# A change to a kernel

A Trainium2 kernel in Tile for eight cores. Each change is traced through the code before it is run; then its result is given, and at the end why.

## The inputs

From the reference program:

~~~python
kernel_name = 'mk_vit_tower_d1_tok_img768_r4_6ebbcb'
~~~

The reference program's inputs, by name, type and shape, before any split over the cores:

~~~text
x: bfloat16 [32, 3, 96, 96]
L0_tok_W: bfloat16 [192, 768]
L0_tok_b: bfloat16 [192]
L0_attn_w_norm1: bfloat16 [192]
L0_attn_W_in: bfloat16 [384, 192]
L0_attn_W_gate: bfloat16 [384, 192]
L0_attn_W_xproj: bfloat16 [128, 384]
L0_attn_W_dt: bfloat16 [384, 96]
L0_attn_b_dt: bfloat16 [384]
L0_attn_A_log: bfloat16 [384, 16]
L0_attn_D_skip: bfloat16 [384]
L0_attn_W_out: bfloat16 [192, 384]
L0_attn_w_ffn_norm: bfloat16 [192]
L0_attn_W_up: bfloat16 [512, 192]
L0_attn_W_gate_ffn: bfloat16 [512, 192]
L0_attn_W_down: bfloat16 [192, 512]
L0_ffn_scale: bfloat16 [192]
L0_ffn_gate_w: bfloat16 [16, 192]
L0_ffn_gate_b: bfloat16 [16]
L0_ffn_w1: bfloat16 [16, 192, 384]
L0_ffn_b1: bfloat16 [16, 384]
L0_ffn_w2: bfloat16 [16, 192, 192]
L0_ffn_b2: bfloat16 [16, 192]
~~~

## The kernel

This version passes the check below. Lines that stand in the diff are not repeated here, as marked.

~~~python
# ... lines 1 to 3 stand in the diff
from concourse.kernels.custom_comms.mesh import tile_mesh_allgather_device
BF = mybir.dt.bfloat16
# ... lines 6 to 15 stand in the diff
    nc = tc.nc
    ins = {k: v[tuple(slice(None) for _ in v.shape)] for k, v in ins.items()}
    outs = [v[tuple(slice(None) for _ in v.shape)] for v in outs]
    act = nc.scalar.activation
    vec = nc.vector
# ... lines 21 to 62 stand in the diff
        nc.sync.dma_start(out=wfn[:], in_=ins["L0_attn_w_ffn_norm"].rearrange("(j p) -> p j", p=96))
        scl = S([96, 2], BF, "scl")
        nc.sync.dma_start(out=scl[:], in_=ins["L0_ffn_scale"].rearrange("(j p) -> p j", p=96))
        gw = S([16, 192], BF, "gw")
        nc.sync.dma_start(out=gw[:], in_=ins["L0_ffn_gate_w"])
        b2 = S([16, 192], BF, "b2")
# ... lines 69 to 105 stand in the diff
        xp = S([72, 2, 6, 128], BF, "xp")
        for hf in range(2):
            pv = xp[:, hf].rearrange("q w (y x) -> q w y x", x=16)
            sv = xv[:, hf * 8:(hf + 1) * 8].rearrange("q y w x -> q w y x")
            vec.tensor_copy(pv, sv)
        for hf in range(2):
            pb = bank(BF)
# ... lines 113 to 118 stand in the diff
                for j in range(2):
# ... lines 120 to 134 stand in the diff
        h32 = S([96, 2 * NT], F32, "h32")
        vec.tensor_copy(hb[:], hps[0:96, 0:288])
        act(h32[:], hps[0:96, 0:288], F.Copy)
# ... lines 138 to 144 stand in the diff
        def rsqrt(out, ps, scale, bias, nm):
            l = S([96, NT], F32, nm)
            act(l[:], ps[0:96, 0:NT], F.Ln, scale=scale, bias=bias[0:96, :])
            act(out, l[:], F.Exp, scale=-0.5)
# ... lines 149 to 282 stand in the diff
        x1 = S([96, 2 * NT], F32, "x1")
        vec.tensor_tensor(x1[:], ops[0:96, 0:288], u32[:], A.add)
        hx1 = S([96, 2 * NT], F32, "hx1")
# ... lines 286 to 291 stand in the diff
        nc.scalar.preload_act_table(F.Silu)
        hf_ = S([96, 2 * NT], BF, "hf_")
# ... lines 294 to 300 stand in the diff
            for (ps, w) in ((gb, wgfT), (ub, wupT)):
                for i in range(2):
                    m0 = (half * 2 + i) * 128
                    for k in range(2):
# ... lines 305 to 324 stand in the diff
        ru2 = S([96, NT], F32, "ru2")
        rsqrt(ru2[:], v2, 1.0 / 192, eps_ln, "ln5")
        nc.scalar.preload_act_table(F.Silu)
        tT = S([98, 2, NT], BF, "tT")
        gp.memset(tT[96:98, 1, :], 1.0)
        for j in range(2):
            sl = slice(j * NT, (j + 1) * NT)
            vec.scalar_tensor_tensor(tT[0:96, j, :], hc2[:, sl], scl[:, j:j + 1], rt[:], A.mult, A.mult)
# ... lines 333 to 345 stand in the diff
        dd = S([72, 2, 16], F32, "dd")
        vec.tensor_tensor(dd[:], lg[:], m8[:, :, 0:1].to_broadcast([72, 2, 16]), A.subtract)
        th = S([72, 2, 16], F32, "th")
        act(th[:], dd[:], F.Tanh, scale=0.5)
        mk = S([72, 2, 16], F32, "mk")
        vec.tensor_tensor(mk[:], lg[:], m8[:, :, 3:4].to_broadcast([72, 2, 16]), A.is_ge)
        nu = S([72, 2, 16], F32, "nu")
        vec.scalar_tensor_tensor(nu[:], th[:], 1.0, mk[:], A.add, A.mult)
        de = S([72, 2, 16], F32, "de")
        vec.tensor_scalar(de[:], th[:], -1.0, 1.0, A.mult, A.add)
        vec.reciprocal(de[:], de[:])
        vec.tensor_tensor(nu[:], nu[:], de[:], A.mult)
        sm = S([72, 2], F32, "sm")
        vec.reduce_sum(sm[:], nu[:], axis=mybir.AxisListType.X)
        vec.reciprocal(sm[:], sm[:])
        wra = S([72, 2, 2, 16], BF, "wra")
# ... lines 362 to 408 stand in the diff
                o = hf * 192 + j * 96
                tr(op[0:72, o:o + 96], fin[:, j, hf:NT:2], ident[0:96, 0:96])
        mine = S([72, 384], BF, "mine")
        vec.tensor_copy(mine[:], op[0:72, 0:384])
        every = S([72, 8, 384], BF, "every")
        tile_mesh_allgather_device(tc, every[:], mine[:], "R p f -> S p R f", replica_groups=[list(range(8))])
        nc.sync.dma_start(
            out=outs[0].rearrange("b n h -> (b n h)").rearrange("(r p f) -> p r f", r=8, p=72),
            in_=every[:],
        )
~~~

## The check

Each version is built for the chip and then run in the instruction-level simulator with its race detector on. The run must end, and the outputs must be finite and agree with the reference within bounds. A version can fail by a data race, a semaphore race, a deadlock, NaN or inf, wrong values, a read of memory that it has not written, or a refusal by the build. The simulator fills memory that was never written with NaN and refuses most reads of bytes that still belong to an earlier tile. Tile gives a tile its slot at its first write; tiles of one tag take their slots in the order in which the code first writes them, while other ready work may be reordered; a deadlock over slots is found when the kernel is built.

## Change 1, to the kernel above

~~~diff
--- before.py
+++ after.py
@@ -1,3 +1,5 @@
+from contextlib import ExitStack
+import math
 from concourse import mybir
 import concourse.bass as bass
 from concourse.masks import make_identity
@@ -6,10 +8,14 @@
 F32 = mybir.dt.float32
 A = mybir.AluOpType
 F = mybir.ActivationFunctionType
+E = mybir.EngineType
 NT = 144
-SQ = 4
+SPLIT = ((0, 4), (4, 6), (10, 6))
 ALPHA = 1.702
+CL = 7.0 * ALPHA
+SMAX = CL / (1.0 + math.exp(-CL))
 LNEXP = "natural_log_exp_and_others"
+KK = (96, 98)
 def input_shard_spec():
     return {"x": (("core_a", "core_b", "hbm"), None, None, None)}
 def kernel(tc, ins, outs):
@@ -21,42 +27,48 @@
     gp = nc.gpsimd
     mm = nc.tensor.matmul
     tr = nc.tensor.transpose
-    from contextlib import ExitStack
     with ExitStack() as st:
         cp = st.enter_context(tc.sbuf_pool(name="const", bufs=1))
-        pp = st.enter_context(tc.psum_pool(name="ps", bufs=8))
+        pp = st.enter_context(tc.psum_pool(name="ps", bufs=1))
+        st.enter_context(tc.manual_schedule(engines={E.Activation, E.PE}))
         def S(shape, dt, name):
             return cp.tile(shape, dt, name=name)
-        def bank(dt=F32):
-            return pp.tile([128, 512 if dt == F32 else 1024], dt, name="bk", tag="bk")
+        nbk = [0]
+        def bank(dt=F32, tag="bk", bufs=5):
+            nbk[0] += 1
+            return pp.tile([128, 512 if dt == F32 else 1024], dt, name=f"{tag}{nbk[0]}", tag=tag, bufs=bufs)
         x_sb = S([72, 1536], BF, "x_sb")
         nc.sync.dma_start(out=x_sb[:], in_=ins["x"].rearrange("b c (hp py) w -> (b c hp) (py w)", py=16))
         wt_sb = S([96, 2, 768], BF, "wt_sb")
         nc.scalar.dma_start(out=wt_sb[:], in_=ins["L0_tok_W"].rearrange("(j p) d -> p j d", p=96))
-        brow = S([1, 192], BF, "brow")
-        nc.sync.dma_start(out=brow[:], in_=ins["L0_tok_b"].unsqueeze(0))
-        bdt = S([1, 384], BF, "bdt")
-        nc.sync.dma_start(out=bdt[:], in_=ins["L0_attn_b_dt"].unsqueeze(0))
+        brow = S([128, 192], BF, "brow")
+        bdt = S([128, 384], BF, "bdt")
+        junk = S([128, 256], BF, "junk")
+        vec.memset(junk[:].bitcast(F32), 0.0)
+        vec.memset(brow[:].bitcast(F32), 0.0)
+        vec.memset(bdt[:].bitcast(F32), 0.0)
+        nc.sync.dma_start(out=brow[0:1, :], in_=ins["L0_tok_b"].unsqueeze(0))
+        wga = S([128, 3, 192], BF, "wga")
+        nc.sync.dma_start(out=wga[:], in_=ins["L0_attn_W_gate"].rearrange("(j p) d -> p j d", p=128))
         win = S([128, 3, 192], BF, "win")
         nc.sync.dma_start(out=win[:], in_=ins["L0_attn_W_in"].rearrange("(j p) d -> p j d", p=128))
-        wga = S([128, 3, 192], BF, "wga")
-        nc.scalar.dma_start(out=wga[:], in_=ins["L0_attn_W_gate"].rearrange("(j p) d -> p j d", p=128))
+        wdt = S([128, 3, 96], BF, "wdt")
+        nc.sync.dma_start(out=wdt[:], in_=ins["L0_attn_W_dt"].rearrange("(j p) d -> p j d", p=128))
+        wx = S([128, 384], BF, "wx")
+        nc.sync.dma_start(out=wx[:], in_=ins["L0_attn_W_xproj"])
         wn1 = S([96, 2], BF, "wn1")
         nc.sync.dma_start(out=wn1[:], in_=ins["L0_attn_w_norm1"].rearrange("(j p) -> p j", p=96))
-        wx = S([128, 384], BF, "wx")
-        nc.sync.dma_start(out=wx[:], in_=ins["L0_attn_W_xproj"])
-        wdt = S([128, 3, 96], BF, "wdt")
-        nc.scalar.dma_start(out=wdt[:], in_=ins["L0_attn_W_dt"].rearrange("(j p) d -> p j d", p=128))
+        nc.sync.dma_start(out=bdt[0:1, :], in_=ins["L0_attn_b_dt"].unsqueeze(0))
         alog = S([128, 3, 16], BF, "alog")
         nc.sync.dma_start(out=alog[:], in_=ins["L0_attn_A_log"].rearrange("(j p) s -> p j s", p=128))
         dsk = S([128, 3], BF, "dsk")
         nc.sync.dma_start(out=dsk[:], in_=ins["L0_attn_D_skip"].rearrange("(j p) -> p j", p=128))
         wout = S([96, 2, 384], BF, "wout")
         nc.sync.dma_start(out=wout[:], in_=ins["L0_attn_W_out"].rearrange("(j p) d -> p j d", p=96))
+        wgf = S([128, 4, 192], BF, "wgf")
+        nc.sync.dma_start(out=wgf[:], in_=ins["L0_attn_W_gate_ffn"].rearrange("(j p) d -> p j d", p=128))
         wup = S([128, 4, 192], BF, "wup")
         nc.sync.dma_start(out=wup[:], in_=ins["L0_attn_W_up"].rearrange("(j p) d -> p j d", p=128))
-        wgf = S([128, 4, 192], BF, "wgf")
-        nc.sync.dma_start(out=wgf[:], in_=ins["L0_attn_W_gate_ffn"].rearrange("(j p) d -> p j d", p=128))
         wdn = S([96, 2, 512], BF, "wdn")
         nc.sync.dma_start(out=wdn[:], in_=ins["L0_attn_W_down"].rearrange("(j p) d -> p j d", p=96))
         wfn = S([96, 2], BF, "wfn")
@@ -69,37 +81,40 @@
         nc.sync.dma_start(out=b2[:], in_=ins["L0_ffn_b2"])
         ident = S([128, 128], BF, "ident")
         make_identity(nc, ident[:])
-        ones = S([96, 96], BF, "ones")
+        ones = S([128, NT], BF, "ones")
         vec.memset(ones[:], 1.0)
-        orow = S([1, NT], BF, "orow")
-        vec.memset(orow[:], 1.0)
-        eps_n1 = S([128, 1], F32, "eps_n1")
-        vec.memset(eps_n1[:], 1e-11)
-        eps_ln = S([128, 1], F32, "eps_ln")
-        vec.memset(eps_ln[:], 1e-5)
-        eps_f = S([128, 1], F32, "eps_f")
-        vec.memset(eps_f[:], 1e-6)
-        eps_t = S([128, 1], F32, "eps_t")
-        vec.memset(eps_t[:], 1e-10)
+        cst = S([128, 4], F32, "cst")
+        for i, v in enumerate((1e-11, 1e-5, 1e-6, 1e-10)):
+            vec.memset(cst[:, i:i + 1], v)
+        eps_n1, eps_ln, eps_f, eps_t = (cst[:, i:i + 1] for i in range(4))
+        bc = S([128, NT], BF, "bc")
+        vec.memset(bc[:].bitcast(F32), 0.0)
+        wT = S([128, NT], BF, "wT")
+        gp.memset(wT[:].bitcast(F32), 0.0)
+        repl = S([128, 16, 64], BF, "repl")
         gwT = S([98, 2, 16], BF, "gwT")
-        gp.memset(gwT[96:98, :, :], 0.0)
-        nc.sync.dma_start(out=gwT[96:97, 1, :], in_=ins["L0_ffn_gate_b"].unsqueeze(0))
         w1 = S([98, 2, 2, 3072], BF, "w1")
-        gp.memset(w1[96:98, 1, 0, :], 0.0)
-        gp.memset(w1[96:98, 1, 1, :], 1.0)
-        for gl in range(2):
-            nc.sync.dma_start(out=w1[96:97, 1, gl, :].rearrange("p (e f) -> p e f", e=16), in_=ins["L0_ffn_b1"][:, gl * 192:(gl + 1) * 192].unsqueeze(0))
-        for gl in range(2):
-            for kk in range(2):
-                nc.sync.dma_start(
-                    out=w1[0:96, kk, gl, :].rearrange("p (e f) -> p e f", e=16),
-                    in_=ins["L0_ffn_w1"][:, kk * 96:(kk + 1) * 96, gl * 192:(gl + 1) * 192].rearrange("e p f -> p e f"),
-                )
-        repl = S([32, 16, 64], BF, "repl")
-        gp.tensor_copy(repl[:], ident[0:32, 16:32].unsqueeze(2).to_broadcast([32, 16, 64]))
         w2 = S([128, 24, 192], BF, "w2")
-        nc.sync.dma_start(out=w2[:], in_=ins["L0_ffn_w2"].rearrange("e i h -> (e i) h").rearrange("(k p) h -> p k h", p=128))
+        def late_loads():
+            gp.memset(gwT[96:98, :, :], 0.0)
+            nc.sync.dma_start(out=gwT[96:97, 1, :], in_=ins["L0_ffn_gate_b"].unsqueeze(0))
+            gp.memset(w1[96:98, 1, 0, :].bitcast(F32), 0.0)
+            gp.memset(w1[96:98, 1, 1, :], 1.0)
+            for gl in range(2):
+                for kk in range(2):
+                    nc.sync.dma_start(
+                        out=w1[0:96, kk, gl, :].rearrange("p (e f) -> p e f", e=16),
+                        in_=ins["L0_ffn_w1"][:, kk * 96:(kk + 1) * 96, gl * 192:(gl + 1) * 192].rearrange("e p f -> p e f"),
+                    )
+                nc.sync.dma_start(out=w1[96:97, 1, gl, :].rearrange("p (e f) -> p e f", e=16), in_=ins["L0_ffn_b1"][:, gl * 192:(gl + 1) * 192].unsqueeze(0))
+            nc.sync.dma_start(out=w2[:], in_=ins["L0_ffn_w2"].rearrange("e i h -> (e i) h").rearrange("(k p) h -> p k h", p=128))
+            gp.tensor_copy(repl[:], ident[:, 16:32].unsqueeze(2).to_broadcast([128, 16, 64]))
+        dbank = pp.tile([128, 512], F32, name="dbank", tag="dum", bufs=1)
+        def warm(n, cols=256):
+            for _ in range(n):
+                mm(dbank[:, 0:cols], junk[:, 0:128], junk[:, 0:cols], start=True, stop=True)
         nc.scalar.preload_act_table_set(LNEXP)
+        warm(12)
         xT = S([128, 2, 432], BF, "xT")
         wtT = S([128, 2, 3, 192], BF, "wtT")
         xv = x_sb[:].rearrange("q (y w x) -> q y w x", y=16, w=6)
@@ -113,6 +128,7 @@
             for w in range(6):
                 tr(pb[:, w * 72:(w + 1) * 72], xp[:, hf, w, :], ident[0:72, 0:72])
             vec.tensor_copy(xT[:, hf, :], pb[:, 0:432])
+        warm(1)
         for hf in range(2):
             pb = bank(BF)
             for c in range(3):
@@ -120,15 +136,18 @@
                     o = c * 192 + j * 96
                     k0 = c * 256 + hf * 128
                     tr(pb[:, o:o + 96], wt_sb[:, j, k0:k0 + 128], ident[0:96, 0:96])
-            act(wtT[:, hf].rearrange("p c h -> p (c h)"), pb[:, 0:576], F.Copy)
+            if hf == 0:
+                act(wtT[:, hf].rearrange("p c h -> p (c h)"), pb[:, 0:576], F.Copy)
+            else:
+                vec.tensor_copy(wtT[:, hf].rearrange("p c h -> p (c h)"), pb[:, 0:576])
         hps = bank()
         for j in range(2):
-            o = hps[0:96, j * NT:(j + 1) * NT]
-            mm(o, brow[0:1, j * 96:(j + 1) * 96], orow[:], start=True, stop=False)
-            for hf in range(2):
-                xr = xT[:, hf, :].rearrange("p (v c q) -> p c q v", v=2, c=3)
+            mm(hps[0:96, j * NT:(j + 1) * NT], brow[:, j * 96:(j + 1) * 96], ones[:], start=(j == 0), stop=False, skip_group_check=True)
+        for hf in range(2):
+            xr = xT[:, hf, :].rearrange("p (v c q) -> p c q v", v=2, c=3)
+            for j in range(2):
                 for c in range(3):
-                    mm(o, wtT[:, hf, c, j * 96:(j + 1) * 96], xr[:, c], start=False, stop=(hf == 1 and c == 2))
+                    mm(hps[0:96, j * NT:(j + 1) * NT], wtT[:, hf, c, j * 96:(j + 1) * 96], xr[:, c], start=False, stop=(hf == 1 and c == 2), skip_group_check=True)
         def j2(t):
             return t.rearrange("p (j t) -> p j t", j=2)
         hb = S([96, 2 * NT], BF, "hb")
@@ -138,7 +157,7 @@
         def colsum(src):
             ps = bank()
             for j in range(2):
-                mm(ps[0:96, 0:NT], ones[:], src[:, j * NT:(j + 1) * NT], start=(j == 0), stop=(j == 1))
+                mm(ps[0:96, 0:NT], ones[0:96, 0:96], src[:, j * NT:(j + 1) * NT], start=(j == 0), stop=(j == 1))
             return ps
         def bc2(t):
             return t.unsqueeze(1).to_broadcast([96, 2, NT])
@@ -149,134 +168,185 @@
         def center(dst, src32, srcb):
             ps = colsum(srcb)
             vec.scalar_tensor_tensor(j2(dst), bc2(ps[0:96, 0:NT]), -1.0 / 192, j2(src32), A.mult, A.add)
-        hc = S([96, 2 * NT], F32, "hc")
-        center(hc[:], h32[:], hb[:])
-        sq = S([96, 2 * NT], BF, "sq")
-        act(sq[:], hc[:], F.Square)
-        vps = colsum(sq[:])
-        rn = S([96, NT], F32, "rn")
-        rsqrt(rn[:], vps, (1 + 1e-6) / 192, eps_n1, "ln1")
-        hn = S([96, 2 * NT], BF, "hn")
-        for j in range(2):
-            sl = slice(j * NT, (j + 1) * NT)
-            vec.scalar_tensor_tensor(hn[:, sl], hc[:, sl], wn1[:, j:j + 1], rn[:], A.mult, A.mult)
-        ru = S([96, NT], F32, "ru")
-        rsqrt(ru[:], vps, 1.0 / 192, eps_ln, "ln2")
-        u32 = S([96, 2 * NT], F32, "u32")
-        gp.tensor_tensor(j2(u32[:]), j2(hc[:]), bc2(ru[:]), A.mult)
-        def prepT(name, src, nj, pin, ncol, kt, dst_rows):
-            dst = S([dst_rows, ncol, nj * pin], BF, name)
+        def prepT(name, src, nj, pin, ncol, kt, rows):
+            dst = S([rows, ncol, nj * pin], BF, name)
             pb = bank(BF)
             for k in range(ncol):
                 for j in range(nj):
                     o = k * nj * pin + j * pin
                     tr(pb[0:kt, o:o + pin], src[:, j, k * kt:(k + 1) * kt], ident[0:pin, 0:pin])
             return dst, pb
-        wgaT, pb = prepT("wgaT", wga, 3, 128, 2, 96, 96)
-        vec.tensor_copy(wgaT[:].rearrange("p a b -> p (a b)"), pb[0:96, 0:768])
-        winT, pb = prepT("winT", win, 3, 128, 2, 96, 96)
-        act(winT[:].rearrange("p a b -> p (a b)"), pb[0:96, 0:768], F.Copy)
-        wdtT, pb = prepT("wdtT", wdt, 3, 128, 1, 96, 96)
-        vec.tensor_copy(wdtT[:, 0, :], pb[0:96, 0:384])
+        def flat(t):
+            return t.rearrange("p a b -> p (a b)")
+        wgaT, pbg = prepT("wgaT", wga, 3, 128, 2, 96, 96)
+        hc = S([96, 2 * NT], F32, "hc")
+        center(hc[:], h32[:], hb[:])
+        vec.tensor_copy(flat(wgaT[:]), pbg[0:96, 0:768])
+        winT, pbi = prepT("winT", win, 3, 128, 2, 96, 96)
+        sq = S([96, 2 * NT], BF, "sq")
+        act(sq[:], hc[:], F.Square)
+        vps = colsum(sq[:])
+        vec.tensor_copy(flat(winT[:]), pbi[0:96, 0:768])
+        rn = S([96, NT], F32, "rn")
+        rsqrt(rn[:], vps, (1 + 1e-6) / 192, eps_n1, "ln1")
+        ru = S([96, NT], F32, "ru")
+        rsqrt(ru[:], vps, 1.0 / 192, eps_ln, "ln2")
+        Am = S([128, 48], F32, "Am")
+        act(Am[:], flat(alog[:]), F.Exp)
+        nc.scalar.preload_act_table(F.Sigmoid)
+        hn = S([96, 2 * NT], BF, "hn")
+        for j in range(2):
+            sl = slice(j * NT, (j + 1) * NT)
+            vec.scalar_tensor_tensor(hn[:, sl], hc[:, sl], wn1[:, j:j + 1], rn[:], A.mult, A.mult)
+        u32 = S([96, 2 * NT], F32, "u32")
+        gp.tensor_tensor(j2(u32[:]), j2(hc[:]), bc2(ru[:]), A.mult)
+        wdtT, pbd = prepT("wdtT", wdt, 3, 128, 1, 96, 96)
+        vec.tensor_copy(wdtT[:, 0, :], pbd[0:96, 0:384])
         wxT = S([128, 3, 32], BF, "wxT")
-        pb = bank(BF)
+        pbx = bank(BF)
         for k in range(3):
-            tr(pb[:, k * 128:(k + 1) * 128], wx[:, k * 128:(k + 1) * 128], ident[:])
-        vec.tensor_copy(wxT[:], pb[:, 0:384].rearrange("p (k r) -> p k r", k=3)[:, :, 96:128])
+            tr(pbx[:, k * 128:(k + 1) * 128], wx[:, k * 128:(k + 1) * 128], ident[:])
+        vec.tensor_copy(wxT[:], pbx[:, 0:384].rearrange("p (k r) -> p k r", k=3)[:, :, 96:128])
         mT = S([128, 3, 384], BF, "mT")
-        for k in range(3):
-            pm = bank()
-            mm(pm[:, 0:384], wx[0:96, k * 128:(k + 1) * 128], wdtT[:, 0, :], start=True, stop=True)
-            act(mT[:, k, :], pm[:, 0:384], F.Copy)
-        Am = S([128, 48], F32, "Am")
-        act(Am[:], alog[:].rearrange("p j s -> p (j s)"), F.Exp)
-        vec.tensor_scalar(Am[:], Am[:], -1.0, None, A.mult)
         ddg = S([128, 3, 128], BF, "ddg")
         for j in range(3):
             gp.tensor_tensor(ddg[:, j, :], ident[:], dsk[:, j:j + 1].to_broadcast([128, 128]), A.mult)
+        late_loads()
+        vec.tensor_scalar(Am[:], Am[:], -1.0, None, A.mult)
         gps = bank()
         zps = bank()
+        warm(4)
         for (ps, w) in ((gps, wgaT), (zps, winT)):
             for j in range(3):
                 for k in range(2):
                     mm(ps[:, j * NT:(j + 1) * NT], w[:, k, j * 128:(j + 1) * 128], hn[:, k * NT:(k + 1) * NT], start=(k == 0), stop=(k == 1))
+        for k in range(3):
+            pm = bank(tag="aux", bufs=2)
+            mm(pm[:, 0:384], wx[0:96, k * 128:(k + 1) * 128], wdtT[:, 0, :], start=True, stop=True)
+            if k == 0:
+                act(mT[:, k, :], pm[:, 0:384], F.Copy)
+            else:
+                vec.tensor_copy(mT[:, k, :], pm[:, 0:384])
         sg = S([128, 432], F32, "sg")
         act(sg[:], gps[:, 0:432], F.Sigmoid)
         nc.scalar.preload_act_table_set(LNEXP)
         z = S([128, 432], BF, "z")
         vec.tensor_tensor(z[:], zps[:, 0:432], sg[:], A.mult)
-        xps = bank()
-        for k in range(3):
-            mm(xps[0:32, 0:NT], wxT[:, k, :], z[:, k * NT:(k + 1) * NT], start=(k == 0), stop=(k == 2))
-        bc = S([32, NT], BF, "bc")
-        vec.tensor_copy(bc[:], xps[0:32, 0:NT])
         dps = bank()
         for j in range(3):
-            o = dps[:, j * NT:(j + 1) * NT]
-            mm(o, bdt[0:1, j * 128:(j + 1) * 128], orow[:], start=True, stop=False)
+            mm(dps[:, j * NT:(j + 1) * NT], bdt[:, j * 128:(j + 1) * 128], ones[:], start=(j == 0), stop=False, skip_group_check=True)
+        warm(3)
+        for j in range(3):
             for k in range(3):
-                mm(o, mT[:, k, j * 128:(j + 1) * 128], z[:, k * NT:(k + 1) * NT], start=False, stop=(k == 2))
+                mm(dps[:, j * NT:(j + 1) * NT], mT[:, k, j * 128:(j + 1) * 128], z[:, k * NT:(k + 1) * NT], start=False, stop=(k == 2), skip_group_check=True)
+            if j == 0:
+                xps = bank()
+                for k in range(3):
+                    mm(xps[0:32, 0:NT], wxT[:, k, :], z[:, k * NT:(k + 1) * NT], start=(k == 0), stop=(k == 2))
         dmn = S([128, 432], F32, "dmn")
         del_ = S([128, 432], F32, "del_")
-        dt = S([128, 432], F32, "dt")
+        dt = bank()
         dtz = S([128, 432], BF, "dtz")
-        vec.tensor_scalar(dmn[:], dps[:, 0:432], 30.0, None, A.min)
-        act(dmn[:], dmn[:], F.Exp)
-        act(del_[:], dmn[:], F.Ln, bias=1.0)
-        vec.tensor_tensor(dt[:], dps[:, 0:432], del_[:], A.max)
-        vec.tensor_tensor(dtz[:], dt[:], z[:], A.mult)
+        jparts = (slice(0, NT), slice(NT, 3 * NT))
+        for sl in jparts:
+            vec.tensor_scalar(dmn[:, sl], dps[:, sl], 30.0, None, A.min)
+        vec.tensor_copy(bc[0:32, :], xps[0:32, 0:NT])
         BCb = S([128, 32, NT], BF, "BCb")
         def bcast(r0, n):
-            pb = bank()
+            pb = pp.tile([128, 1024], F32, name=f"bcp{r0}", tag="bk2", bufs=1)
+            hlf = n // 2
+            pv = pb[:].rearrange("p (a b) -> p a b", a=2)[:, :, 0:hlf * NT]
             for i in range(n):
-                mm(pb[:, i * NT:(i + 1) * NT], ident[0:32, r0 + i:r0 + i + 1].to_broadcast([32, 128]), bc[:], start=True, stop=True)
-            act(BCb[:, r0:r0 + n, :].rearrange("p a b -> p (a b)"), pb[:, 0:n * NT], F.Copy)
-        yps = bank()
+                o = (i // hlf) * 512 + (i % hlf) * NT
+                mm(pb[:, o:o + NT], ident[:, r0 + i:r0 + i + 1].to_broadcast([128, 128]), bc[:], start=True, stop=True)
+            act(BCb[:, r0:r0 + n, :].rearrange("p (a i) t -> p a (i t)", a=2), pv, F.Copy)
+        for i, sl in enumerate(jparts):
+            act(dmn[:, sl], dmn[:, sl], F.Exp)
+            act(del_[:, sl], dmn[:, sl], F.Ln, bias=1.0)
+            vec.tensor_tensor(dt[:, sl], dps[:, sl], del_[:, sl], A.max)
+            vec.tensor_tensor(dtz[:, sl], dt[:, sl], z[:, sl], A.mult)
+            if i == 0:
+                bcast(0, 4)
+        yps = bank(tag="y", bufs=1)
         for j in range(3):
             mm(yps[:, j * NT:(j + 1) * NT], ddg[:, j, :], z[:, j * NT:(j + 1) * NT], start=(j == 0), stop=False, skip_group_check=True)
-        nch = 16 // SQ
-        chunks = {}
-        for q in range(nch):
-            for j in range(3):
-                at = S([128, SQ, NT], BF, f"a{q}_{j}")
-                gp.memset(at[:].rearrange("p s (b l) -> p s b l", l=36)[:, :, :, 0], 0.0)
-                chunks[q, j] = at
-        for q in range(nch):
-            s0 = q * SQ
-            bcast(s0, 3)
-            bcast(s0 + 3, 1)
-            bcast(16 + s0, 3)
-            bcast(16 + s0 + 3, 1)
-            for j in range(3):
-                at = chunks[q, j]
-                dv = dt[:, j * NT:(j + 1) * NT].rearrange("p (b l) -> p b l", l=36)[:, :, 1:36]
-                for s in range(SQ):
-                    av = at[:, s, :].rearrange("p (b l) -> p b l", l=36)[:, :, 1:36]
-                    act(av, dv, F.Exp, scale=Am[:, j * 16 + s0 + s:j * 16 + s0 + s + 1])
-                bx = S([128, SQ, NT], BF, f"bx{q}_{j}")
-                eng = vec if (q == 0 and j == 0) else gp
-                eng.tensor_tensor(bx[:], dtz[:, j * NT:(j + 1) * NT].unsqueeze(1).to_broadcast([128, SQ, NT]), BCb[:, s0:s0 + SQ, :], A.mult)
-                hs = S([128, SQ, NT], BF, f"hs{q}_{j}")
-                vec.tensor_tensor_scan(hs[:].rearrange("p s t -> p (s t)"), at[:].rearrange("p s t -> p (s t)"), bx[:].rearrange("p s t -> p (s t)"), 0.0, A.mult, A.add)
-                hC = S([128, SQ, NT], BF, f"hC{q}_{j}")
-                vec.tensor_tensor(hC[:], hs[:], BCb[:, 16 + s0:16 + s0 + SQ, :], A.mult)
-                for s in range(SQ):
-                    mm(yps[:, j * NT:(j + 1) * NT], ident[:], hC[:, s, :], start=False, stop=(q == nch - 1 and s == SQ - 1), skip_group_check=True)
-        woutT, pb = prepT("woutT", wout, 2, 96, 3, 128, 128)
-        act(woutT[:].rearrange("p a b -> p (a b)"), pb[:, 0:576], F.Copy)
-        wgfT, pb = prepT("wgfT", wgf, 4, 128, 2, 96, 96)
-        act(wgfT[:].rearrange("p a b -> p (a b)"), pb[0:96, 0:1024], F.Copy)
-        wupT, pb = prepT("wupT", wup, 4, 128, 2, 96, 96)
-        act(wupT[:].rearrange("p a b -> p (a b)"), pb[0:96, 0:1024], F.Copy)
-        wdnT, pb = prepT("wdnT", wdn, 2, 96, 4, 128, 128)
-        act(wdnT[:].rearrange("p a b -> p (a b)"), pb[:, 0:768], F.Copy)
-        pb = bank(BF)
-        for k in range(2):
-            tr(pb[0:96, k * 16:(k + 1) * 16], gw[:, k * 96:(k + 1) * 96], ident[0:16, 0:16])
-        act(gwT[0:96].rearrange("p a b -> p (a b)"), pb[0:96, 0:32], F.Copy)
+        chunks = [(s0, n, j) for (s0, n) in SPLIT for j in range(3)]
+        at = {}
+        for c in chunks:
+            s0, n, j = c
+            at[c] = S([128, n, NT], BF, f"a{s0}_{j}")
+            gp.memset(at[c][:].rearrange("p s (b l) -> p s b l", l=36)[:, :, :, 0], 0.0)
+        def exps(c):
+            s0, n, j = c
+            dv = dt[:, j * NT:(j + 1) * NT].rearrange("p (b l) -> p b l", l=36)[:, :, 1:36]
+            for s in range(n):
+                av = at[c][:, s, :].rearrange("p (b l) -> p b l", l=36)[:, :, 1:36]
+                act(av, dv, F.Exp, scale=Am[:, j * 16 + s0 + s:j * 16 + s0 + s + 1])
+        bx, hs, hC = {}, {}, {}
+        def mkbx(c, eng):
+            s0, n, j = c
+            bx[c] = S([128, n, NT], BF, f"bx{s0}_{j}")
+            eng.tensor_tensor(bx[c][:], dtz[:, j * NT:(j + 1) * NT].unsqueeze(1).to_broadcast([128, n, NT]), BCb[:, s0:s0 + n, :], A.mult)
+        def scan(c):
+            s0, n, j = c
+            hs[c] = S([128, n, NT], BF, f"hs{s0}_{j}")
+            vec.tensor_tensor_scan(flat(hs[c][:]), flat(at[c][:]), flat(bx[c][:]), 0.0, A.mult, A.add)
+        def mkhc(c, eng):
+            s0, n, j = c
+            hC[c] = S([128, n, NT], BF, f"hC{s0}_{j}")
+            eng.tensor_tensor(hC[c][:], hs[c][:], BCb[:, 16 + s0:16 + s0 + n, :], A.mult)
+        def ymm(c, last):
+            s0, n, j = c
+            for s in range(n):
+                mm(yps[:, j * NT:(j + 1) * NT], ident[:], hC[c][:, s, :], start=False, stop=last and s == n - 1, skip_group_check=True)
+        preps = {}
+        def prep(i):
+            if i == 0:
+                preps["woutT"], pb = prepT("woutT", wout, 2, 96, 3, 128, 128)
+                act(flat(preps["woutT"][:]), pb[:, 0:576], F.Copy)
+            elif i == 1:
+                preps["wgfT"], pb = prepT("wgfT", wgf, 4, 128, 2, 96, 96)
+                act(flat(preps["wgfT"][:]), pb[0:96, 0:1024], F.Copy)
+            elif i == 2:
+                preps["wupT"], pb = prepT("wupT", wup, 4, 128, 2, 96, 96)
+                act(flat(preps["wupT"][:]), pb[0:96, 0:1024], F.Copy)
+            elif i == 3:
+                preps["wdnT"], pb = prepT("wdnT", wdn, 2, 96, 4, 128, 128)
+                act(flat(preps["wdnT"][:]), pb[:, 0:768], F.Copy)
+            elif i == 4:
+                pb = bank(BF)
+                for k in range(2):
+                    tr(pb[0:96, k * 16:(k + 1) * 16], gw[:, k * 96:(k + 1) * 96], ident[0:16, 0:16])
+                act(flat(gwT[0:96]), pb[0:96, 0:32], F.Copy)
+        exps(chunks[0])
+        mkbx(chunks[0], vec)
+        bcast(16, 4)
+        for i, c in enumerate(chunks):
+            if i + 1 < len(chunks):
+                exps(chunks[i + 1])
+                mkbx(chunks[i + 1], gp)
+            if i == 0:
+                bcast(4, 6)
+            if i == 1:
+                bcast(20, 6)
+            if i == 3:
+                bcast(10, 6)
+            if i == 4:
+                bcast(26, 6)
+            scan(c)
+            mkhc(c, vec)
+            if i >= 1:
+                ymm(chunks[i - 1], False)
+            if i >= 3:
+                prep(i - 3)
+            warm(3 if i >= 3 else 1)
+        ymm(chunks[-1], True)
+        nc.scalar.preload_act_table_set(LNEXP)
+        woutT, wgfT, wupT, wdnT = (preps[k] for k in ("woutT", "wgfT", "wupT", "wdnT"))
         yb = S([128, 432], BF, "yb")
         vec.tensor_copy(yb[:], yps[:, 0:432])
         ops = bank()
+        warm(2)
         for j in range(2):
             for k in range(3):
                 mm(ops[0:96, j * NT:(j + 1) * NT], woutT[:, k, j * 96:(j + 1) * 96], yb[:, k * NT:(k + 1) * NT], start=(k == 0), stop=(k == 2))
@@ -286,6 +356,7 @@
         gp.tensor_tensor(hx1[:], h32[:], x1[:], A.add)
         sq1 = S([96, 2 * NT], BF, "sq1")
         act(sq1[:], x1[:], F.Square)
+        warm(7)
         fps = colsum(sq1[:])
         rf = S([96, NT], F32, "rf")
         rsqrt(rf[:], fps, 1.0 / 192, eps_f, "ln3")
@@ -294,7 +365,9 @@
         for j in range(2):
             sl = slice(j * NT, (j + 1) * NT)
             vec.scalar_tensor_tensor(hf_[:, sl], x1[:, sl], wfn[:, j:j + 1], rf[:], A.mult, A.mult)
+        warm(9)
         ff = S([128, 4, NT], BF, "ff")
+        gbs, ubs = [], []
         for half in range(2):
             gb = bank()
             ub = bank()
@@ -305,20 +378,23 @@
                         mm(ps[:, i * NT:(i + 1) * NT], w[:, k, m0:m0 + 128], hf_[:, k * NT:(k + 1) * NT], start=(k == 0), stop=(k == 1))
             gs = S([128, 288], BF, f"gs{half}")
             act(gs[:], gb[:, 0:288], F.Silu)
-            vec.tensor_tensor(ff[:, half * 2:half * 2 + 2, :].rearrange("p a b -> p (a b)"), ub[:, 0:288], gs[:], A.mult)
+            vec.tensor_tensor(flat(ff[:, half * 2:half * 2 + 2, :]), ub[:, 0:288], gs[:], A.mult)
         nc.scalar.preload_act_table_set(LNEXP)
         dn = bank()
-        for j in range(2):
-            for k in range(4):
-                mm(dn[0:96, j * NT:(j + 1) * NT], wdnT[:, k, j * 96:(j + 1) * 96], ff[:, k, :], start=(k == 0), stop=(k == 3))
+        warm(4)
+        for k in range(4):
+            for j in range(2):
+                mm(dn[0:96, j * NT:(j + 1) * NT], wdnT[:, k, j * 96:(j + 1) * 96], ff[:, k, :], start=(k == 0 and j == 0), stop=(k == 3), skip_group_check=True)
         h2b = S([96, 2 * NT], BF, "h2b")
         vec.tensor_tensor(h2b[:], dn[0:96, 0:288], hx1[:], A.add)
         h2 = S([96, 2 * NT], F32, "h2")
         vec.tensor_tensor(h2[:], dn[0:96, 0:288], hx1[:], A.add)
         hc2 = S([96, 2 * NT], F32, "hc2")
+        warm(4)
         center(hc2[:], h2[:], h2b[:])
         sq2 = S([96, 2 * NT], BF, "sq2")
         act(sq2[:], hc2[:], F.Square)
+        warm(7)
         v2 = colsum(sq2[:])
         rt = S([96, NT], F32, "rt")
         rsqrt(rt[:], v2, (1 + 1e-5) / 192, eps_t, "ln4")
@@ -333,13 +409,13 @@
         res = S([96, 2 * NT], F32, "res")
         gp.tensor_tensor(j2(res[:]), j2(hc2[:]), bc2(ru2[:]), A.mult)
         gp.tensor_tensor(res[:], res[:], h2[:], A.add)
-        KK = (96, 98)
+        warm(8)
         lps = bank()
         for hf in range(2):
             for k in range(2):
                 mm(lps[0:72, hf * 16:(hf + 1) * 16], tT[0:KK[k], k, hf * 72:(hf + 1) * 72], gwT[0:KK[k], k, :], start=(k == 0), stop=(k == 1))
         lg = S([72, 2, 16], F32, "lg")
-        vec.tensor_copy(lg[:].rearrange("p a b -> p (a b)"), lps[0:72, 0:32])
+        vec.tensor_copy(flat(lg[:]), lps[0:72, 0:32])
         m8 = S([72, 2, 8], F32, "m8")
         for hf in range(2):
             vec.max(out=m8[:, hf, :], in_=lg[:, hf, :])
@@ -362,47 +438,57 @@
         smb = sm[:].unsqueeze(2).to_broadcast([72, 2, 16])
         vec.tensor_tensor(wra[:, :, 0, :], nu[:], smb, A.mult)
         vec.scalar_tensor_tensor(wra[:, :, 1, :], nu[:], 1.0 / ALPHA, smb, A.mult, A.mult)
-        wTp = bank(BF)
-        for hf in range(2):
-            tr(wTp[0:32, hf * 72:(hf + 1) * 72], wra[:, hf].rearrange("p a e -> p (a e)"), ident[0:72, 0:72])
-        wT = S([32, NT], BF, "wT")
-        vec.tensor_copy(wT[:], wTp[0:32, 0:NT])
-        acc = bank()
-        for j in range(2):
-            mm(acc[0:96, j * NT:(j + 1) * NT], b2[:, j * 96:(j + 1) * 96], wT[0:16, :], start=(j == 0), stop=False, skip_group_check=True)
-        CL = 7.0 * ALPHA
-        import math
-        SMAX = CL / (1.0 + math.exp(-CL))
-        for g in range(8):
-            e0 = 2 * g
-            gb = bank()
-            lb = bank()
-            wb = bank()
-            for gl, ps in ((0, gb), (1, lb)):
+        gbk, lbk, wbk, ag, sls, lcs = {}, {}, {}, {}, {}, {}
+        def up(g):
+            gbk[g] = bank(tag="bk", bufs=5)
+            lbk[g] = bank(tag="bk", bufs=5)
+            for gl, ps in ((0, gbk[g]), (1, lbk[g])):
                 for m in range(3):
                     r0 = (g * 3 + m) * 128
                     for k in range(2):
                         mm(ps[:, m * NT:(m + 1) * NT], w1[0:KK[k], k, gl, r0:r0 + 128], tT[0:KK[k], k, :], start=(k == 0), stop=(k == 1))
+            sls[g] = S([128, 432], BF, f"sl{g}")
+            act(sls[g][:], gbk[g][:, 0:432], F.Silu, scale=ALPHA)
+            lcs[g] = S([128, 432], BF, f"lc{g}")
+            vec.tensor_scalar(lcs[g][:], lbk[g][:, 0:432], 8.0, -6.0, A.min, A.max)
+        def mid(g):
+            wb = bank(tag="aux", bufs=2)
+            e0 = 2 * g
             for m in range(3):
                 if m == 1:
-                    lw = repl[:, e0:e0 + 2, :].rearrange("p a b -> p (a b)")
+                    lw = flat(repl[:, e0:e0 + 2, :])
                 else:
                     e = 16 + e0 + m // 2
-                    lw = ident[0:32, e:e + 1].to_broadcast([32, 128])
+                    lw = ident[:, e:e + 1].to_broadcast([128, 128])
                 mm(wb[:, m * NT:(m + 1) * NT], lw, wT[:], start=True, stop=True)
-            sl_ = S([128, 432], BF, f"sl{g}")
-            act(sl_[:], gb[:, 0:432], F.Silu, scale=ALPHA)
-            lc = S([128, 432], BF, f"lc{g}")
-            vec.tensor_scalar(lc[:], lb[:, 0:432], 8.0, -6.0, A.min, A.max)
             xw = S([128, 432], BF, f"xw{g}")
-            vec.scalar_tensor_tensor(xw[:], sl_[:], SMAX, wb[:, 0:432], A.min, A.mult)
-            ag = S([128, 3, NT], BF, f"ag{g}")
-            gp.tensor_tensor(ag[:].rearrange("p a b -> p (a b)"), xw[:], lc[:], A.mult)
+            vec.scalar_tensor_tensor(xw[:], sls[g][:], SMAX, wb[:, 0:432], A.min, A.mult)
+            ag[g] = S([128, 3, NT], BF, f"ag{g}")
+            eng = vec if g == 7 else gp
+            eng.tensor_tensor(flat(ag[g][:]), xw[:], lcs[g][:], A.mult)
+        acc = bank(tag="y", bufs=1)
+        def down(g):
             for m in range(3):
                 for j in range(2):
-                    mm(acc[0:96, j * NT:(j + 1) * NT], w2[:, g * 3 + m, j * 96:(j + 1) * 96], ag[:, m, :], start=False, stop=(g == 7 and m == 2), skip_group_check=True)
+                    mm(acc[0:96, j * NT:(j + 1) * NT], w2[:, g * 3 + m, j * 96:(j + 1) * 96], ag[g][:, m, :], start=False, stop=(g == 7 and m == 2), skip_group_check=True)
+        up(0)
+        up(1)
+        wTp = bank(BF, tag="aux", bufs=2)
+        for hf in range(2):
+            tr(wTp[0:32, hf * 72:(hf + 1) * 72], flat(wra[:, hf]), ident[0:72, 0:72])
+        vec.tensor_copy(wT[0:32, :], wTp[0:32, 0:NT])
+        for j in range(2):
+            mm(acc[0:96, j * NT:(j + 1) * NT], b2[:, j * 96:(j + 1) * 96], wT[0:16, :], start=(j == 0), stop=False, skip_group_check=True)
+        for g in range(8):
+            mid(g)
+            if g + 2 < 8:
+                up(g + 2)
+            if g >= 1:
+                down(g - 1)
+        warm(4)
+        down(7)
         fin = S([96, 2, NT], BF, "fin")
-        vec.tensor_tensor(fin[:].rearrange("p a b -> p (a b)"), acc[0:96, 0:288], res[:], A.add)
+        vec.tensor_tensor(flat(fin[:]), acc[0:96, 0:288], res[:], A.add)
         op = bank(BF)
         for hf in range(2):
             for j in range(2):
~~~

### Trace

1. Hunks in order.
 - Imports and constants: `SPLIT` replaces `SQ`, and `SMAX` and `KK` move to module level.
 - Pools: `ps` gets default bufs=1, with per-tile tags `bk` (5), `aux` (2), `y` (1), `bk2` (1, two banks) and `dum` (1). Activation and PE go on a manual schedule.
 - Loads: `brow`, `bdt`, `bc` and `wT` grow to 128 rows and are zeroed first. `w1`, `w2`, `gwT` and `repl` move into `late_loads`.
 - `hps`, `dps` and `dn` are accumulated in interleaved order inside one bank.
 - `dt` moves to PSUM, and `bcast` writes two banks per tile.
 - The scan is cut into nine chunks of 4, 6 and 6 states.
 - The expert loop becomes `up`, `mid` and `down`, two groups ahead.

2. Zeroed operands. `vec.memset(brow[:].bitcast(F32), 0.0)` covers 192 bf16 as 96 words, then the DMA fills row 0. `bdt` is 384 bf16, or 192 words, filled the same way. `ones` is `[128, NT]`, all 1.0. The product over 128 rows is therefore row 0 plus zeros, which is the bias. `bc` and `wT` have 144 elements, or 72 words. Rows 0 to 31 are written later, by `bc[0:32, :]` and `wT[0:32, :]`; the other rows are zero, not NaN. `junk` is fully written before `warm(12)`.

3. Does `start=(j == 0)` on `hps` lose a sum? The first matmul writes columns 0..143 and clears the bank bits for its quadrants. The j=1 bias matmul finds clear bits at 144..287 and overwrites. The twelve matmuls after that add. No second start occurs in that bank. `dps` follows the same order: j=0 starts, then j=1 and j=2 overwrite cleared columns, then nine matmuls add. `xps` between them is another tile, so its start clears another bank. In `dn`, only k=0, j=0 starts; k=0, j=1 overwrites and k=1..3 add. The Trainium skill's PSUM page gives exactly this idiom, with disjoint columns. `warm` matmuls start only in `dbank`.

4. `dt = bank()` is PSUM fp32. `vec.tensor_tensor(dt[:, sl], dps[:, sl], del_[:, sl], A.max)` has one PSUM input; the `dtz` op reads `dt` from PSUM and `z` from SBUF. The write is 4 bytes wide. GpSimd reads only `dtz`, in SBUF, so no Pool operand lies in PSUM. `exps` reads `dt` on the Activation engine with its scale in SBUF. Activation and Vector meet on this bank, and Tile serialises two engines within a tensor's bank. The `jparts` slices are 0..143 and 144..431, which together cover all 432 columns.

5. `bcast(r0, n)`. For n=4, hlf=2: o = 0, 144, 512, 656. For n=6, hlf=3: o = 0, 144, 288, 512, 656, 800, ending at 944. Each 144-column output stays in one 512-word bank. `pv` takes 0:288 or 0:432 of each half, exactly what was written. The output view `p (a i) t -> p a (i t)` has the same shape, and the row order matches i. The lhsT is `ident` column r0+i broadcast to `[128, 128]`, which picks row r0+i of `bc`. The largest r0+i is 26+5 = 31.

6. Are B and C rows present when they are read?
 - Chunk 0 (0,4,0) uses rows 0..3 from `bcast(0, 4)`. `bcast(16, 4)` precedes its `mkhc`.
 - Chunk 3 (4,6,0) has its bx made at i=2, and `bcast(4, 6)` is at i=0. Its hC is at i=3, and `bcast(20, 6)` is at i=1.
 - Chunk 6 (10,6,0) has bx at i=5 after `bcast(10, 6)` at i=3, and hC at i=6 after `bcast(26, 6)` at i=4.
 - Chunk 8 has bx at i=7. Each read follows its writer in code.
 - Am columns reach 2*16+15 = 47 of 48. The -1 multiply precedes `exps`.
 - The scan restarts at every l=0 through the zeroed column of `at`, so state boundaries carry nothing across.

7. `ymm(chunks[i - 1], False)` for i=1..8 covers chunks 0..7, and `ymm(chunks[-1], True)` covers chunk 8. All 48 products enter `yps`. The stop flag has no effect on data, so giving it only to the last chunk leaves j=0 and j=1 correct.

8. Slots of `bk`, five. Does the long-lived `dt` block the ring? After `dt` come the preps at i=3, 4, 5, 6: four tiles. The fifth, at i=7, may need `dt`'s slot. The last reader, `exps(chunks[8])`, is issued at i=7 before `prep(4)`, so manual Activation order frees it. `pbg` is held across one `colsum` and released by `flat(wgaT[:])`; `pbi` likewise. In the expert part, `up(0)` and `up(1)` hold four. `up(2)` takes the fifth and then a freed slot, such as `gbk[0]`'s, whose Silu was already issued. `acc` under `y` waits for the `yb` copy, which lies far before it. `wTp` and `wb` alternate in `aux`. There is no cycle.

9. Bank total. If every tag reserved its slots for the life of the pool, the sum would be 5+2+2+1+1 = 11 banks against 8. Do all live at once? Early part: `bk`, `aux`, `dum`. Scan: `dum` 1, `yps` 1, `bk2` 2, `dt` plus at most three other `bk`, which is 8. Expert part: `dum` 1, `acc` 1, `aux` 2, `bk` 4, which is 8. `bk2` and `aux` are never needed together, since the `pm` tiles end before `bcast(0, 4)` and `wTp` comes after the last `bcast`. Whether the allocator sums tags or draws slots from one free pool at first write is not shown by any printed line. The second fits; the first refuses. The question stays open and carries the main risk.

10. Late loads. `gp.memset(w1[96:98, 1, 0, :].bitcast(F32), 0.0)` covers 3072 bf16 as 1536 words. Row 97 then holds 0 for gl=0 and 1 for gl=1. Row 96 takes b1 by DMA after the memsets. With `tT[96:98, 1, :]` = 1, the linear half gains 1, and the clamp at 8.0 and -6.0 agrees with that. `gwT` rows 96..97 are zero plus the gate bias, and `prep(4)` fills 0..95. `repl` is now 128 rows from `ident[:, 16:32]`; `ident` is complete from `make_identity`.

11. Expert indices. For g=0, m=0 picks e=16, m=1 picks repl experts 0 and 1, 64 columns each, and m=2 picks e=17. g=7 gives 30 and 31. `up(g + 2)` runs for g=0..5, so groups 2..7 are covered. `down(g - 1)` covers 0..6, then `down(7)`. The b2 matmul with start precedes every `down`, and both halves of `acc` are initialised as in step 3. `sls[g]` and `lcs[g]` exist before `mid(g)`. In `xw`, the inputs are one SBUF and one PSUM operand. The g=7 multiply on Vector reads two SBUF tiles that both start at partition 0.

12. Weighing. Values, order, operand legality and slot order all close. The riskiest new access is the two-bank `bcast` read with its later consumers, closed by `pv` covering exactly the written columns and by the loop placement in step 6. What remains is the tag sum of 11 banks. The peak of simultaneous tiles is 8, and a tile gets its slot only at first write, so fitting is the likelier forecast. A build refusal for PSUM space is the alternative.

Verdict before the run: it passes the check (chance of passing: 62 in 100).

### Result

The version was refused by the build.

~~~text
ValueError: Not enough space for pool "ps" with 22 kb per partition, max_allocated=0 in MemoryType.PSUM. There was 8 banks left
Pool allocated at kernel.py:39
~~~

## Trying a fix

Step 9 left this open: pool "ps" asks for its 11 banks, the message's 22 kb, against "8 banks left". A repair must drop three: bcast halves can share aux's two slots, and bk can take four. Then prep(3) must not need dt's slot before exps(chunks[8]).

~~~diff
--- before.py
+++ after.py
@@ -35,5 +35,5 @@
             return cp.tile(shape, dt, name=name)
         nbk = [0]
-        def bank(dt=F32, tag="bk", bufs=5):
+        def bank(dt=F32, tag="bk", bufs=4):
             nbk[0] += 1
             return pp.tile([128, 512 if dt == F32 else 1024], dt, name=f"{tag}{nbk[0]}", tag=tag, bufs=bufs)
@@ -254,11 +254,10 @@
         BCb = S([128, 32, NT], BF, "BCb")
         def bcast(r0, n):
-            pb = pp.tile([128, 1024], F32, name=f"bcp{r0}", tag="bk2", bufs=1)
             hlf = n // 2
-            pv = pb[:].rearrange("p (a b) -> p a b", a=2)[:, :, 0:hlf * NT]
-            for i in range(n):
-                o = (i // hlf) * 512 + (i % hlf) * NT
-                mm(pb[:, o:o + NT], ident[:, r0 + i:r0 + i + 1].to_broadcast([128, 128]), bc[:], start=True, stop=True)
-            act(BCb[:, r0:r0 + n, :].rearrange("p (a i) t -> p a (i t)", a=2), pv, F.Copy)
+            for r in (r0, r0 + hlf):
+                pb = bank(tag="aux", bufs=2)
+                for i in range(hlf):
+                    mm(pb[:, i * NT:(i + 1) * NT], ident[:, r + i:r + i + 1].to_broadcast([128, 128]), bc[:], start=True, stop=True)
+                act(flat(BCb[:, r:r + hlf, :]), pb[:, 0:hlf * NT], F.Copy)
         for i, sl in enumerate(jparts):
             act(dmn[:, sl], dmn[:, sl], F.Exp)
@@ -338,6 +337,6 @@
             if i >= 1:
                 ymm(chunks[i - 1], False)
-            if i >= 3:
-                prep(i - 3)
+            if i >= 4:
+                prep(i - 4)
             warm(3 if i >= 3 else 1)
         ymm(chunks[-1], True)
@@ -441,6 +440,6 @@
         gbk, lbk, wbk, ag, sls, lcs = {}, {}, {}, {}, {}, {}
         def up(g):
-            gbk[g] = bank(tag="bk", bufs=5)
-            lbk[g] = bank(tag="bk", bufs=5)
+            gbk[g] = bank(tag="bk", bufs=4)
+            lbk[g] = bank(tag="bk", bufs=4)
             for gl, ps in ((0, gbk[g]), (1, lbk[g])):
                 for m in range(3):
~~~

The tags now sum to 4 + 2 + 1 + 1 = 8 banks, or 16 kb. At most four bk tiles are live, in the expert part, and each reused slot has its readers earlier in code; prep(0) to prep(4) still all run, at i=4 to 8. The halves keep every BCb row. The new risk is a slot deadlock under the manual orders, or a second fault in SBUF space or scheduling that the refusal hid. Chance of passing: 80 in 100.

The patched version passed the check.

The run confirms that the pool fits at 8 banks and the slots do not deadlock; the patched version was not run on a chip. The patch cures the fault. It gives up the fifth `bk` slot and the two-bank `bcast` tiles. That `prep` had to move one round later is not proven, since no run tested it alone. Another place to mend is `aux`: its tiles could use `bk2`'s single slot, with `bk` at four, which also sums to 8 banks; this was not run.

## Why change 1 failed

The build sizes a pool as the sum over its tags of slots times slot size, and, with no tile placed by `offset=` as here, tags used at different times in the kernel do not share space. The rule shows in the refusal itself, which counts `aux` and `bk2` in full although their uses lie apart. The kernel before the change had one tag with `bufs=8` and one-bank tiles, exactly 8 banks.

On a chip. The build refuses this version, so no program exists and nothing reaches a chip.

The trace in hindsight. Step 9 formed the right sum, then set it aside for a count of tiles live at once. Step 12 let "a tile gets its slot only at first write" decide. That rule says when a tile takes a slot of its tag. It does not make the slots of `aux` and `bk2` share banks. Refusal was the forecast to make from the printed `bufs` values.

Step 9 also disagrees with step 8. Step 8 has `up(2)` take the fifth `bk` slot, while step 9 counts "`bk` 4" in the expert part. With five, its own sum is 1+1+2+5 = 9, already past 8 even under the sharing assumption. The patched version lowers `bk` to four as well as removing `bk2`; removing `bk2` alone would have left 9.

To carry over. When a change splits one PSUM tag into several, add slots times banks over all tags of the pool, counting a 4 KiB tile as two banks, and compare with the banks left for the pool, here 8. Do not substitute a peak of simultaneously live tiles.
